# A change to a kernel

A Trainium2 kernel in raw Bass. Each change is traced through the code before it is run; then its result is given, and at the end why.

## The inputs

From the reference program:

~~~python
kernel_name = 'mk_adaln_d1_jaxref_r4_5c3852'
~~~

The reference program's inputs, by name, type and shape:

~~~text
L0_attn_x: float32 [2, 4096, 256]
L0_attn_time_maa_x: float32 [256]
L0_attn_time_maa: float32 [4, 1, 1, 256]
L0_attn_maa_w1: float32 [128, 256]
L0_attn_maa_w2: float32 [4, 32, 256]
L0_attn_decay_w1: float32 [64, 256]
L0_attn_decay_w2: float32 [64, 256]
L0_attn_aaa_w1: float32 [16, 256]
L0_attn_aaa_w2: float32 [16, 256]
L0_attn_kkk_w1: float32 [16, 256]
L0_attn_kkk_w2: float32 [16, 256]
L0_attn_gate_w1: float32 [128, 256]
L0_attn_gate_w2: float32 [128, 256]
L0_attn_ma_w1: float32 [16, 256]
L0_attn_ma_w2: float32 [16, 256]
L0_attn_mk_w1: float32 [16, 256]
L0_attn_mk_w2: float32 [16, 256]
L0_attn_time_decay: float32 [256]
L0_attn_time_faaaa: float32 [256]
L0_attn_time_aaaaa: float32 [256]
L0_attn_time_misc_a: float32 [256]
L0_attn_time_misc_k: float32 [256]
L0_attn_Wr: float32 [256, 256]
L0_attn_Wk: float32 [256, 256]
L0_attn_Wv: float32 [256, 256]
L0_attn_Wo: float32 [256, 256]
L0_attn_ln_w: float32 [256]
L0_attn_ln_b: float32 [256]
L0_ffn_wqkv: float32 [2, 256, 1536]
L0_ffn_q_scale: float32 [2, 64]
L0_ffn_k_scale: float32 [2, 64]
L0_ffn_wo: float32 [2, 512, 256]
L0_ffn_ln_g: float32 [2, 256]
L0_ffn_ln_b: float32 [2, 256]
L0_ffn_w1: float32 [2, 256, 1364]
L0_ffn_b1: float32 [2, 1364]
L0_ffn_w2: float32 [2, 682, 256]
L0_ffn_b2: float32 [2, 256]
L0_c: float32 [2, 256]
L0_wmod: float32 [256, 1536]
~~~

## The kernel

This version passes the check below. Parts that the changes do not touch are left out, as marked.

~~~python
import math
import concourse.bass as bass
from concourse import mybir
from contextlib import ExitStack
F32 = mybir.dt.float32
BF16 = mybir.dt.bfloat16
ALU = mybir.AluOpType
ACT = mybir.ActivationFunctionType
AX = mybir.AxisListType
P = 128
NB = 2
C = 256
CC = C // P
HS = 16
CH = 16
NCH = P // CH
# ... lines 17 to 43 left out
        self.sem, self.step, self.ahead = sem, step, ahead
    def after(self, unit, back=0):
        return (unit + (self.ahead + 1 - back)) * self.step
def signals(nc, ctx, names, streams, tag, ahead=START):
    out = {}
    for item in names.split():
        name, _, step = item.partition(":")
        made = [Signal(ctx.enter_context(nc.semaphore(f"{tag}_{name}{b}")), int(step or 1), ahead) for b in range(streams)]
        out[name] = made
    return out
def start_signals(nc, plain, *tables):
    with nc.Block() as block:
        @block.gpsimd
        def _(pool):
            for sem in plain:
                pool.sem_clear(sem)
            for table in tables:
                for made in table.values():
                    for s in made:
                        pool.sem_clear(s.sem)
                        pool.sem_inc(s.sem, s.ahead * s.step)
def setup_stage(nc, persist, a):
    modc, rows, constant = persist["modc"], persist["rows"], persist["const"]
    with ExitStack() as ctx:
        sb = lambda n, s, d=F32: ctx.enter_context(nc.sbuf_tensor(n, s, d))
        sem = lambda n: ctx.enter_context(nc.semaphore(n))
# ... lines 70 to 82 left out
        pm = ctx.enter_context(nc.psum_tensor("pmod", [P, 512], F32))
        pr = [ctx.enter_context(nc.psum_tensor(f"prow{k}", [P, 512], F32)) for k in range(2)]
# ... lines 85 to 151 left out
def mix_stage(nc, persist, a, T):
# ... lines 153 to 155 left out
    with ExitStack() as ctx:
        sb = lambda n, s, d=F32: [ctx.enter_context(nc.sbuf_tensor(f"{n}{b}", s, d)) for b in range(NB)]
        wp = ctx.enter_context(nc.sbuf_tensor("mixw", [P, ncols], F32))
        ones16 = ctx.enter_context(nc.sbuf_tensor("ones16", [P, P], F32))
        bonus = ctx.enter_context(nc.sbuf_tensor("bonus", [P, CC, P], F32))
        resets = ctx.enter_context(nc.sbuf_tensor("resets", [P, CC * P], F32))
# ... lines 162 to 170 left out
        gam, gami, gamp = (sb(n, full) for n in ("gam", "gami", "gamp"))
        kkn, aa, ba, m1, pq, kf, k2, k3, rk3 = (sb(n, full) for n in ("kkn", "aa", "ba", "m1", "pq", "kf", "k2", "k3", "rk3"))
        cm = sb("cm", [P, NCH, 2, CC, 2, CH])
        bk = sb("bk", [P, 2, CC, P])
# ... lines 175 to 177 left out
        pause = ctx.enter_context(nc.sbuf_tensor("pause", [P, NB], F32))
        bank = [[ctx.enter_context(nc.psum_tensor(f"mx{n}{b}", [P, 512], F32)) for n in "ABCD"] for b in range(NB)]
        S = signals(nc, ctx, "x_in:16 stats mean_var ln_var rstd xn xT carry h xx mix lo lo_tanh pm01 pm23 tm01 tm23 xm01 xm23 hidden rk_ps v_ps "
                    "hidden_sb rk_sb v_sb da_ps mm_ps g_ps kk_ps zb gates g_sb kk sq norm_ps clamped ln_norm inv_norm "
                    "abs_z exp_z ln_z min_z log_sig sig mk wm ek cum cprev gam gami gamp kkn a_t q_t aa ba b_t m1 pq kf "
                    "k2 k3 k_t rk3 rk_ps2 rkv gl vT_ps vT bkT_ps bkT bk_cm stored:48 t_stored:128", NB, "mx")
        s_w, s_c = ctx.enter_context(nc.semaphore("mx_w")), ctx.enter_context(nc.semaphore("mx_c"))
        start_signals(nc, (s_w, s_c), S)
# ... lines 186 to 188 left out
        chunks = lambda t: t.rearrange("p g (c t) -> p c g t", t=CH)
        by_head = lambda t, x: t[:, :, x].rearrange("t h g i -> t g h i")
        vc = lambda name, c: vec[:, VECS.index(name), c:c + 1]
        with nc.Block() as block:
            @block.sync
            def _(sp):
# ... lines 195 to 201 left out
                def window(i, more):
                    for b in range(NB):
                        sp.wait_ge(S["a_t"][b].sem, S["a_t"][b].after(i))
                        sp.wait_ge(S["q_t"][b].sem, S["q_t"][b].after(i))
                        sp.wait_ge(S["bk_cm"][b].sem, S["bk_cm"][b].after(i))
                        sp.dma_start(a["cm"][bass.ds(i, 1), :, :, :, b].rearrange("o p c x g y t -> (o p) (c x) (g y t)"),
                                     cm[b][:].rearrange("p c x g y t -> p (c x) (g y t)")).then_inc(S["stored"][b].sem, 16)
# ... lines 209 to 233 left out
            def _(dve):
                def window(i, more):
# ... lines 236 to 247 left out
                        dve.wait_ge(S["v_ps"][b].sem, S["v_ps"][b].after(i, 1))
                        nc.vector.tensor_tensor(xm[b][:, 2:4], tm[b][:, 2:4], h[b][:, :, 1:P + 1].unsqueeze(1).broadcast_to([P, 2, CC, P]),
                                                ALU.add).then_inc(S["xm23"][b].sem, 1)
                    for b in range(NB):
                        dve.wait_ge(S["kk_ps"][b].sem, S["kk_ps"][b].after(i))
                        dve.wait_ge(S["rk_sb"][b].sem, S["rk_sb"][b].after(i))
                        nc.vector.tensor_tensor(kk[b][:], bank[b][0][:, 0:C].rearrange("p (c t) -> p c t", c=CC), k[b][:],
                                                ALU.add).then_inc(S["kk"][b].sem, 1)
                    for b in range(NB):
                        dve.wait_ge(S["zb"][b].sem, S["zb"][b].after(i))
                        nc.vector.tensor_scalar(nm[b][:], zb[b][:], 0.0, None, ALU.min).then_inc(S["min_z"][b].sem, 1)
                        dve.wait_ge(S["gates"][b].sem, S["gates"][b].after(i))
                        nc.vector.tensor_scalar(mkp[b][:], tmk[b][:], 0.5, 0.5, ALU.mult, ALU.add).then_inc(S["mk"][b].sem, 1)
                        nc.vector.tensor_scalar(aa[b][:], ta[b][:], -0.5, -0.5, ALU.mult, ALU.add).then_inc(S["aa"][b].sem, 1)
                        nc.vector.tensor_scalar(m1[b][:], tma[b][:], -1.0, None, ALU.add).then_inc(S["m1"][b].sem, 1)
                        dve.wait_ge(S["norm_ps"][b].sem, S["norm_ps"][b].after(i))
                        nc.vector.tensor_scalar(nn[b][:], bank[b][0][:, C:2 * C].rearrange("p (c t) -> p c t", c=CC), 1e-24, None,
                                                ALU.max).then_inc(S["clamped"][b].sem, 1)
                        dve.wait_ge(S["m1"][b].sem, S["m1"][b].after(i))
                        nc.vector.scalar_tensor_tensor(out=pq[b][:], in0=ta[b][:], scalar=-1.0, in1=m1[b][:], op0=ALU.add,
                                                       op1=ALU.mult).then_inc(S["pq"][b].sem, 1)
                    if more:
                        for b in range(NB):
                            dve.wait_ge(S["x_in"][b].sem, S["x_in"][b].after(i + 1))
                            nc.vector.bn_stats(st[b][:], xt[b][:]).then_inc(S["stats"][b].sem, 1)
                    if more:
                        for b in range(NB):
                            dve.wait_ge(S["stats"][b].sem, S["stats"][b].after(i + 1))
                            dve.wait_ge(S["ln_var"][b].sem, S["ln_var"][b].after(i + 1, 1))
                            nc.vector.memset(pause[:, b:b + 1], 0.0)
                            nc.vector.bn_aggr(mv[b][:], st[b][:]).then_inc(S["mean_var"][b].sem, 1)
                    for b in range(NB):
                        dve.wait_ge(S["ln_z"][b].sem, S["ln_z"][b].after(i))
                        dve.wait_ge(S["min_z"][b].sem, S["min_z"][b].after(i))
                        nc.vector.tensor_tensor(L1[b][:], nm[b][:], lz[b][:], ALU.subtract).then_inc(S["log_sig"][b].sem, 1)
                        dve.wait_ge(S["pq"][b].sem, S["pq"][b].after(i))
                        nc.vector.tensor_scalar(kf[b][:], pq[b][:], -0.25, 1.0, ALU.mult, ALU.add).then_inc(S["kf"][b].sem, 1)
                    for b in range(NB):
                        dve.wait_ge(S["mk"][b].sem, S["mk"][b].after(i))
                        dve.wait_ge(S["log_sig"][b].sem, S["log_sig"][b].after(i))
                        nc.vector.scalar_tensor_tensor(out=wm[b][:], in0=L1[b][:], scalar=-0.5, in1=mkp[b][:], op0=ALU.add,
                                                       op1=ALU.mult).then_inc(S["wm"][b].sem, 1)
                        dve.wait_ge(S["kf"][b].sem, S["kf"][b].after(i))
                        nc.vector.tensor_tensor(k2[b][:], k[b][:], kf[b][:], ALU.mult).then_inc(S["k2"][b].sem, 1)
                    if more:
                        for b in range(NB):
                            dve.wait_ge(S["rstd"][b].sem, S["rstd"][b].after(i + 1))
                            dve.wait_ge(S["xT"][b].sem, S["xT"][b].after(i + 1, 1))
                            nc.vector.tensor_scalar(xn[b][:], xt[b][:], mv[b][:, 0:1], rstd[b][:], ALU.subtract, ALU.mult
                                                    ).then_inc(S["xn"][b].sem, 1)
                    for b in range(NB):
                        dve.wait_ge(S["sig"][b].sem, S["sig"][b].after(i))
                        nc.vector.tensor_tensor_scan(flat(cum[b]), resets[:], flat(sg[b]), 0.0, ALU.mult, ALU.add
                                                     ).then_inc(S["cum"][b].sem, 1)
                    for b in range(NB):
                        dve.wait_ge(S["inv_norm"][b].sem, S["inv_norm"][b].after(i))
                        nc.vector.tensor_tensor(kkn[b][:], kk[b][:], rn[b][:], ALU.mult).then_inc(S["kkn"][b].sem, 1)
                        dve.wait_ge(S["k2"][b].sem, S["k2"][b].after(i))
                        dve.wait_ge(S["ek"][b].sem, S["ek"][b].after(i))
                        nc.vector.tensor_tensor(k3[b][:], k2[b][:], ek[b][:], ALU.mult).then_inc(S["k3"][b].sem, 1)
                    if more:
                        for b in range(NB):
                            dve.wait_ge(S["h"][b].sem, S["h"][b].after(i + 1))
                            nc.vector.tensor_tensor(xx[b][:], h[b][:, :, 0:P], h[b][:, :, 1:P + 1], ALU.subtract
                                                    ).then_inc(S["xx"][b].sem, 1)
                    if more:
                        for b in range(NB):
                            dve.wait_ge(S["xx"][b].sem, S["xx"][b].after(i + 1))
                            dve.wait_ge(S["lo"][b].sem, S["lo"][b].after(i + 1, 1))
                            for c in range(CC):
                                last = nc.vector.scalar_tensor_tensor(out=mix[b][:, c, :], in0=xx[b][:, c, :], scalar=vc("maa_x", c),
                                                                      in1=h[b][:, c, 1:P + 1], op0=ALU.mult, op1=ALU.add)
                            last.then_inc(S["mix"][b].sem, 1)
                    for b in range(NB):
                        dve.wait_ge(S["stored"][b].sem, S["stored"][b].after(i, 1))
                        dve.wait_ge(S["kkn"][b].sem, S["kkn"][b].after(i))
                        dve.wait_ge(S["gamp"][b].sem, S["gamp"][b].after(i))
                        dve.wait_ge(S["bkT_ps"][b].sem, S["bkT_ps"][b].after(i, 1))
# ... lines 326 to 332 stand in the diff
                    for b in range(NB):
                        dve.wait_ge(S["rk_ps2"][b].sem, S["rk_ps2"][b].after(i))
                        nc.vector.tensor_tensor(gr[b][:, 1], bank[b][1][:, 0:C].rearrange("p (c t) -> p c t", c=CC), v[b][:],
                                                ALU.mult).then_inc(S["rkv"][b].sem, 1)
                dve.wait_ge(s_w, 48)
                for b in range(NB):
                    nc.vector.memset(h[b][:], 0.0)
                for c in range(CC):
                    last = nc.vector.tensor_scalar(bonus[:, c, :], ones16[:], vc("faaaa", c), None, ALU.mult)
                last.then_inc(s_c, 1)
                for b in range(NB):
                    dve.wait_ge(S["x_in"][b].sem, S["x_in"][b].after(0))
                    nc.vector.bn_stats(st[b][:], xt[b][:]).then_inc(S["stats"][b].sem, 1)
                for b in range(NB):
                    dve.wait_ge(S["stats"][b].sem, S["stats"][b].after(0))
                    dve.wait_ge(S["ln_var"][b].sem, S["ln_var"][b].after(0, 1))
                    nc.vector.memset(pause[:, b:b + 1], 0.0)
                    nc.vector.bn_aggr(mv[b][:], st[b][:]).then_inc(S["mean_var"][b].sem, 1)
                for b in range(NB):
                    dve.wait_ge(S["rstd"][b].sem, S["rstd"][b].after(0))
                    dve.wait_ge(S["xT"][b].sem, S["xT"][b].after(0, 1))
                    nc.vector.tensor_scalar(xn[b][:], xt[b][:], mv[b][:, 0:1], rstd[b][:], ALU.subtract, ALU.mult
                                            ).then_inc(S["xn"][b].sem, 1)
                for b in range(NB):
                    dve.wait_ge(S["h"][b].sem, S["h"][b].after(0))
                    nc.vector.tensor_tensor(xx[b][:], h[b][:, :, 0:P], h[b][:, :, 1:P + 1], ALU.subtract
                                            ).then_inc(S["xx"][b].sem, 1)
                for b in range(NB):
                    dve.wait_ge(S["xx"][b].sem, S["xx"][b].after(0))
                    dve.wait_ge(S["lo"][b].sem, S["lo"][b].after(0, 1))
                    for c in range(CC):
                        last = nc.vector.scalar_tensor_tensor(out=mix[b][:, c, :], in0=xx[b][:, c, :], scalar=vc("maa_x", c),
                                                              in1=h[b][:, c, 1:P + 1], op0=ALU.mult, op1=ALU.add)
                    last.then_inc(S["mix"][b].sem, 1)
                with dve.Fori(0, NW - 1) as i:
                    window(i, True)
                window(NW - 1, False)
            @block.gpsimd
            def _(pool):
                with pool.Fori(0, NW) as i:
                    for b in range(NB):
                        pool.wait_ge(S["tm01"][b].sem, S["tm01"][b].after(i))
                        pool.wait_ge(S["v_ps"][b].sem, S["v_ps"][b].after(i, 1))
                        nc.gpsimd.tensor_tensor(xm[b][:, 0:2], tm[b][:, 0:2], h[b][:, :, 1:P + 1].unsqueeze(1).broadcast_to([P, 2, CC, P]),
                                                ALU.add).then_inc(S["xm01"][b].sem, 1)
                    for b in range(NB):
                        pool.wait_ge(S["cum"][b].sem, S["cum"][b].after(i))
                        nc.gpsimd.tensor_tensor(cprev[b][:], cum[b][:], sg[b][:], ALU.subtract).then_inc(S["cprev"][b].sem, 1)
                    for b in range(NB):
                        pool.wait_ge(S["kkn"][b].sem, S["kkn"][b].after(i))
                        pool.wait_ge(S["aa"][b].sem, S["aa"][b].after(i))
                        nc.gpsimd.tensor_tensor(ba[b][:], kkn[b][:], aa[b][:], ALU.mult).then_inc(S["ba"][b].sem, 1)
                        pool.wait_ge(S["k3"][b].sem, S["k3"][b].after(i))
                        nc.gpsimd.tensor_tensor(rk3[b][:], r[b][:], k3[b][:], ALU.mult).then_inc(S["rk3"][b].sem, 1)
                        pool.wait_ge(S["gam"][b].sem, S["gam"][b].after(i))
                        pool.wait_ge(S["stored"][b].sem, S["stored"][b].after(i, 1))
                        nc.gpsimd.tensor_tensor(cm[b][:, :, 0, :, 1, :], chunks(r[b][:]), chunks(gam[b][:]), ALU.mult).then_inc(S["q_t"][b].sem, 1)
# ... lines 390 to 399 stand in the diff
                    for b in range(NB):
                        act.wait_ge(S["lo"][b].sem, S["lo"][b].after(i))
                        act.wait_ge(S["pm23"][b].sem, S["pm23"][b].after(i, 1))
                        nc.scalar.activation(lot[b][:], bank[b][0][:, 0:P], ACT.Tanh).then_inc(S["lo_tanh"][b].sem, 1)
                def window(i, more):
                    for b in range(NB):
                        act.wait_ge(S["hidden"][b].sem, S["hidden"][b].after(i))
                        act.wait_ge(S["kk_ps"][b].sem, S["kk_ps"][b].after(i, 1))
                        act.wait_ge(S["g_ps"][b].sem, S["g_ps"][b].after(i, 1))
                        nc.scalar.activation(th_w[b][0:64, :], bank[b][1][0:64, 0:P], ACT.Tanh)
                        nc.scalar.copy(th_w[b][64:128, :], bank[b][1][64:128, 0:P])
                        nc.scalar.activation(th_g[b][:], bank[b][1][:, P:2 * P], ACT.Tanh)
                        nc.scalar.activation(th_k[b][0:64, :], bank[b][1][0:64, 2 * P:3 * P], ACT.Tanh)
                        nc.scalar.copy(th_k[b][64:128, :], bank[b][1][64:128, 2 * P:3 * P]).then_inc(S["hidden_sb"][b].sem, 1)
                        act.wait_ge(S["rk_ps"][b].sem, S["rk_ps"][b].after(i))
                        act.wait_ge(S["q_t"][b].sem, S["q_t"][b].after(i, 1))
                        act.wait_ge(S["k2"][b].sem, S["k2"][b].after(i, 1))
                        nc.scalar.copy(flat(r[b]), bank[b][0][:, 0:C])
                        nc.scalar.copy(flat(k[b]), bank[b][0][:, C:2 * C]).then_inc(S["rk_sb"][b].sem, 1)
                        act.wait_ge(S["v_ps"][b].sem, S["v_ps"][b].after(i))
                        act.wait_ge(S["rkv"][b].sem, S["rkv"][b].after(i, 1))
                        nc.scalar.copy(flat(v[b]), bank[b][2][:, 0:C]).then_inc(S["v_sb"][b].sem, 1)
                    for b in range(NB):
                        act.wait_ge(S["da_ps"][b].sem, S["da_ps"][b].after(i))
                        act.wait_ge(S["pq"][b].sem, S["pq"][b].after(i, 1))
                        act.wait_ge(S["aa"][b].sem, S["aa"][b].after(i, 1))
                        act.wait_ge(S["abs_z"][b].sem, S["abs_z"][b].after(i, 1))
                        for c in range(CC):
                            last = nc.scalar.activation(zb[b][:, c, :], bank[b][3][:, c * P:(c + 1) * P], ACT.Identity, bias=vc("decay", c))
                        last.then_inc(S["zb"][b].sem, 1)
                        for c in range(CC):
                            nc.scalar.activation(ta[b][:, c, :], bank[b][3][:, C + c * P:C + (c + 1) * P], ACT.Tanh, scale=0.5,
                                                 bias=half[:, 0, c:c + 1])
                        act.wait_ge(S["mm_ps"][b].sem, S["mm_ps"][b].after(i))
                        for c in range(CC):
                            nc.scalar.activation(tma[b][:, c, :], bank[b][1][:, c * P:(c + 1) * P], ACT.Tanh, scale=0.5,
                                                 bias=half[:, 1, c:c + 1])
                        for c in range(CC):
                            last = nc.scalar.activation(tmk[b][:, c, :], bank[b][1][:, C + c * P:C + (c + 1) * P], ACT.Tanh, scale=0.5,
                                                        bias=half[:, 2, c:c + 1])
                        last.then_inc(S["gates"][b].sem, 1)
                    act.preload_act_table_set(LN_EXP)
                    for b in range(NB):
                        act.wait_ge(S["kk"][b].sem, S["kk"][b].after(i))
                        nc.scalar.activation(sq[b][:], kk[b][:], ACT.Square).then_inc(S["sq"][b].sem, 1)
                        act.wait_ge(S["g_ps"][b].sem, S["g_ps"][b].after(i))
                        act.wait_ge(S["stored"][b].sem, S["stored"][b].after(i, 1))
                        nc.scalar.copy(gr[b][:, 0].rearrange("p c t -> p (c t)"), bank[b][2][:, 0:C]).then_inc(S["g_sb"][b].sem, 1)
                        act.wait_ge(S["vT_ps"][b].sem, S["vT_ps"][b].after(i))
                        act.wait_ge(S["t_stored"][b].sem, S["t_stored"][b].after(i, 1))
                        nc.scalar.copy(by_head(vt[b], 0), bank[b][2][:, C:2 * C].rearrange("t (g h i) -> t g h i", g=CC, h=HP)).then_inc(S["vT"][b].sem, 1)
                        act.wait_ge(S["zb"][b].sem, S["zb"][b].after(i))
                        nc.scalar.activation(az[b][:], zb[b][:], ACT.Abs).then_inc(S["abs_z"][b].sem, 1)
                    if more:
                        for b in range(NB):
                            act.wait_ge(S["mean_var"][b].sem, S["mean_var"][b].after(i + 1))
                            nc.scalar.activation(lnv[b][:], mv[b][:, 1:2], ACT.Ln, bias=const[:, 0:1]).then_inc(S["ln_var"][b].sem, 1)
                            act.wait_ge(S["ln_var"][b].sem, S["ln_var"][b].after(i + 1))
                            act.wait_ge(S["xn"][b].sem, S["xn"][b].after(i + 1, 1))
                            nc.scalar.activation(rstd[b][:], lnv[b][:], ACT.Exp, scale=-0.5).then_inc(S["rstd"][b].sem, 1)
                    for b in range(NB):
                        act.wait_ge(S["abs_z"][b].sem, S["abs_z"][b].after(i))
                        nc.scalar.activation(ez[b][:], az[b][:], ACT.Exp, scale=-1.0).then_inc(S["exp_z"][b].sem, 1)
                    for b in range(NB):
                        act.wait_ge(S["exp_z"][b].sem, S["exp_z"][b].after(i))
                        nc.scalar.activation(lz[b][:], ez[b][:], ACT.Ln, bias=const[:, 1:2]).then_inc(S["ln_z"][b].sem, 1)
                    for b in range(NB):
                        act.wait_ge(S["clamped"][b].sem, S["clamped"][b].after(i))
                        nc.scalar.activation(az[b][:], nn[b][:], ACT.Ln, scale=LNSCALE).then_inc(S["ln_norm"][b].sem, 1)
                        act.wait_ge(S["log_sig"][b].sem, S["log_sig"][b].after(i))
                        nc.scalar.activation(sg[b][:], L1[b][:], ACT.Exp).then_inc(S["sig"][b].sem, 1)
                    for b in range(NB):
                        act.wait_ge(S["ln_norm"][b].sem, S["ln_norm"][b].after(i))
                        nc.scalar.activation(rn[b][:], az[b][:], ACT.Exp, scale=-0.5, bias=const[:, 2:3]).then_inc(S["inv_norm"][b].sem, 1)
                        act.wait_ge(S["wm"][b].sem, S["wm"][b].after(i))
                        nc.scalar.activation(ek[b][:], wm[b][:], ACT.Exp).then_inc(S["ek"][b].sem, 1)
                    if more:
                        for b in range(NB):
# ... lines 478 to 487 left out
                    for b in range(NB):
# ... lines 489 to 491 left out
                        nc.scalar.activation(gami[b][:], cum[b][:], ACT.Exp, scale=KAPPA).then_inc(S["gami"][b].sem, 1)
# ... lines 493 to 525 left out
            def _(pe):
# ... lines 527 to 545 left out
                def window(i, more):
# ... lines 547 to 604 left out
                        for b in range(NB):
                            pe.wait_ge(S["mix"][b].sem, S["mix"][b].after(i + 1))
                            project(bank[b][0][:, 0:P], "maa1", 0, P, mix[b]).then_inc(S["lo"][b].sem, 1)
                    for b in range(NB):
                        A, B, Cb, D = bank[b]
                        pe.wait_ge(S["rk3"][b].sem, S["rk3"][b].after(i))
                        pe.wait_ge(S["gates"][b].sem, S["gates"][b].after(i))
                        for c in range(CC):
                            last = mm(B[:, c * P:(c + 1) * P], bonus[:, c, :], rk3[b][:, c, :], start=True, stop=True)
                        last.then_inc(S["rk_ps2"][b].sem, 1)
                    if more:
                        mixtures(i + 1)
                    for b in range(NB):
                        A, B, Cb, D = bank[b]
                        pe.wait_ge(S["b_t"][b].sem, S["b_t"][b].after(i))
                        pe.wait_ge(S["k_t"][b].sem, S["k_t"][b].after(i))
                        pe.wait_ge(S["clamped"][b].sem, S["clamped"][b].after(i))
                        pe.wait_ge(S["rkv"][b].sem, S["rkv"][b].after(i))
                        for g in range(CC):
                            nc.tensor.transpose(A[:, C + g * P:C + (g + 1) * P], bk[b][:, 0, g], ident[:])
                        for g in range(CC):
                            last = nc.tensor.transpose(B[:, C + g * P:C + (g + 1) * P], bk[b][:, 1, g], ident[:])
                        last.then_inc(S["bkT_ps"][b].sem, 1)
                pe.wait_ge(s_w, 48)
                pe.wait_ge(s_c, 1)
                for b in range(NB):
                    A, B, Cb, D = bank[b]
                    pe.wait_ge(S["xn"][b].sem, S["xn"][b].after(0))
                    pe.wait_ge(S["clamped"][b].sem, S["clamped"][b].after(0, 1))
                    pe.wait_ge(S["kk"][b].sem, S["kk"][b].after(0, 1))
                    for c in range(CC):
                        last = nc.tensor.transpose(A[:, c * P:(c + 1) * P], xn[b][:, c * P:(c + 1) * P], ident[:])
                    last.then_inc(S["xT"][b].sem, 1)
                for b in range(NB):
                    pe.wait_ge(S["mix"][b].sem, S["mix"][b].after(0))
                    project(bank[b][0][:, 0:P], "maa1", 0, P, mix[b]).then_inc(S["lo"][b].sem, 1)
                mixtures(0)
                with pe.Fori(0, NW - 1) as i:
                    window(i, True)
                window(NW - 1, False)
def scan_stage(nc, persist, a, T):
    NU = 2 * (T // P)
    UC = NCH // 2
    BG = NB * CC
    LEAD = 4
    const, ident = persist["const"], persist["ident"]
    with ExitStack() as ctx:
        sb = lambda n, s: ctx.enter_context(nc.sbuf_tensor("sc_" + n, s, F32))
        early = sb("early", [P, UC, 2, NB, CC, 2, CH])
        late = [sb(f"late{k}", [P, UC, NB, CC, 2, CH]) for k in range(2)]
        tok = [sb(f"tok{k}", [P, UC, NB, 2, CC, HS]) for k in range(2)]
        gl = [sb(f"gl{k}", [P, NB, CC, UC]) for k in range(2)]
        v = [sb(f"v{c}", [P, NB, CC, HS]) for c in range(UC)]
        bx, kx = ([sb(f"{n}{k}", [P, BG, HQ, CH]) for k in range(2)] for n in ("bx", "kx"))
        ax, qx, bT, kT = ([sb(f"{n}{c}", [P, BG, HQ, CH]) for c in range(UC)] for n in ("ax", "qx", "bT", "kT"))
        att = [sb(f"att{k}", [P, UC, BG, 4, CH]) for k in range(2)]
        part = [sb(f"part{k}", [P, UC, BG, 4, CH]) for k in range(2)]
        tt = [sb(f"tt{k}", [P, UC, BG, CH]) for k in range(2)]
        d_ak, d_t, d_qb, d_qk = ([sb(f"{n}{k}", [P, BG, HQ, CH]) for k in range(2)] for n in ("d_ak", "d_t", "d_qb", "d_qk"))
        prob = [sb(f"prob{k}", [P, CH, CH]) for k in range(2)]
        sol = [sb(f"sol{k}", [P, CH, CH]) for k in range(2)]
        step_ = sb("step", [P, CH * CH])
        causal, headmask, eye = sb("causal", [P, 2, CH]), sb("headmask", [P, HQ]), sb("eye", [P, CH, CH])
        state = [sb(f"state{k}", [P, BG, HS]) for k in range(2)]
        p_sb, sa_sb, s_sum = sb("p", [P, BG, HS]), sb("sa", [P, BG, HS]), sb("ssum", [P, BG, HS])
        y = [sb(f"y{k}", [P, UC, BG, HS]) for k in range(2)]
        dev, ysq = (sb(n, [P, UC * BG, HS]) for n in ("dev", "ysq"))
        yn = sb("yn", [P, CC, NCH, NB, HS])
        mean, mean16, var, lnv, rs = (sb(n, [P, UC * BG]) for n in ("mean", "mean16", "var", "lnv", "rs"))
        ps = lambda n: ctx.enter_context(nc.psum_tensor("sc_" + n, [P, 512], F32))
        P_ps, SA_ps, S_ps = (ps(n) for n in ("P", "SA", "S"))
        Y_ps, AB_ps = ([ps(f"{n}{k}") for k in range(2)] for n in ("Y", "AB"))
        first16 = lambda bank: bank[:].rearrange("p (q r i) -> p q r i", q=BG, i=HS)[:, :, 0, :]
        S = signals(nc, ctx, "bk_x ab_ps att_sb ax_x kT_x d_ak d_t d_qk d_qb p_ps p_sb sa_ps sa_sb s_ps s_sum s_sb y_ps y_sb",
                    1, "sc", ahead=LEAD)
        S = {k_: v_[0] for k_, v_ in S.items()}
        slot = signals(nc, ctx, "early_in:16 v_in:16", UC, "sl")
        Hf = signals(nc, ctx, "late_in:32 gl_in:16 part_in:16 tt_in:16 att_out:16 part_out:16 prob_in:16 solved inv_out:16 "
# ... lines 683 to 690 stand in the diff
        def first_chunk(w, k):
            return w * NCH + k * UC
        def bg(t):
            return t.rearrange("p b g i -> p (b g) i")
        def halfwise(engine, unit):
            unit(0, 0)
            unit(0, 1)
            unit(1, 0)
            with engine.Fori(1, NU // 2 - 3) as i:
                unit(i, 1)
                unit(i + 1, 0)
            for u in range(NU - 5, NU):
                unit(u // 2, u % 2)
        def exists(w, k, units):
            return not isinstance(w, int) or 2 * w + k + units < NU
        with nc.Block() as block:
            @block.sync
            def _(sp):
                sp.dma_start(causal[:], a["causal"]).then_inc(s_c, 16)
                sp.dma_start(headmask[:], a["headmask"]).then_inc(s_c, 16)
                sp.dma_start(eye[:], a["eye16"][:, 0]).then_inc(s_c, 16)
                def freed(name, n):
                    if not isinstance(n, int) or n >= 0:
                        sp.wait_ge(S[name].sem, S[name].after(n))
                def load_early(w, k, c):
                    sp.wait_ge(S["ab_ps"].sem, S["ab_ps"].after(first_chunk(w, k) + c, UC))
                    sp.dma_start(early[:, c].rearrange("p x b g y t -> p (x b g y t)"),
                                 a["cm"][bass.ds(w, 1), :, k * UC + c].rearrange("o p x b g y t -> (o p) (x b g y t)")
# ... lines 719 to 724 stand in the diff
                def load_late(w, k):
                    freed("kT_x", first_chunk(w, k) - 1 - UC)
                    sp.dma_start(late[k][:].rearrange("p c b g y t -> p c (b g y t)"),
                                 a["cm"][bass.ds(w, 1), :, k * UC:(k + 1) * UC, 0].rearrange("o p c b g y t -> (o p) c (b g y t)")
                                 ).then_inc(Hf["late_in"][k].sem, 16)
                    sp.dma_start(tok[k][:].rearrange("p c b x g i -> p (c b) (x g i)"),
                                 a["tok"][bass.ds(w, 1), :, k * UC:(k + 1) * UC, :, 1:3].rearrange("o p c b x g i -> (o p) (c b) (x g i)")
                                 ).then_inc(Hf["late_in"][k].sem, 16)
                def load_gl(w, k):
                    freed("s_sb", first_chunk(w, k) - 1 - UC)
                    sp.dma_start(gl[k][:].rearrange("p b g c -> p (b g) c"),
                                 a["gl"][bass.ds(w, 1), :, :, :, k * UC:(k + 1) * UC].rearrange("o p b g c -> (o p) (b g) c")
                                 ).then_inc(Hf["gl_in"][k].sem, 16)
                def load_part(w, k):
                    sp.wait_ge(Hf["part_out"][k].sem, Hf["part_out"][k].after(w))
                    for name in ("d_ak", "d_qk", "d_qb"):
                        freed(name, first_chunk(w, k) - 1 - UC)
                    sp.dma_start(part[k][:].rearrange("p c q z t -> p (c q z t)"),
                                 a["part"][bass.ds(w * 2 + k, 1)].rearrange("o p n -> (o p) n")).then_inc(Hf["part_in"][k].sem, 16)
                def pose(w, k):
                    u = bass.ds(w * 2 + k, 1)
                    sp.wait_ge(S["att_sb"].sem, S["att_sb"].after(first_chunk(w, k) + UC - 1))
                    sp.dma_start(a["att"][u].rearrange("o (c q) h m t -> (o h m) c q t", c=UC), att[k][:, :, :, 0, :]
                                 ).then_inc(Hf["att_out"][k].sem, 16)
                    sp.dma_start(a["part"][u].rearrange("o p n -> (o p) n"), att[k][:].rearrange("p c q z t -> p (c q z t)")
                                 ).then_inc(Hf["part_out"][k].sem, 16)
                def load_problem(w, k):
                    sp.wait_ge(Hf["att_out"][k].sem, Hf["att_out"][k].after(w))
                    sp.wait_ge(Hf["solved"][k].sem, Hf["solved"][k].after(w, 1))
                    sp.dma_start(prob[k][:], a["att"][bass.ds(w * 2 + k, 1)].rearrange("o q h m t -> (o q h) m t")
                                 ).then_inc(Hf["prob_in"][k].sem, 16)
                def store_solution(w, k):
                    sp.wait_ge(Hf["solved"][k].sem, Hf["solved"][k].after(w))
                    sp.dma_start(a["inv"][bass.ds(w * 2 + k, 1)].rearrange("o q h m t -> (o q h) m t"), sol[k][:]
                                 ).then_inc(Hf["inv_out"][k].sem, 16)
                def load_t(w, k):
                    sp.wait_ge(Hf["inv_out"][k].sem, Hf["inv_out"][k].after(w))
                    freed("d_t", first_chunk(w, k) - 1 - UC)
                    sp.dma_start(tt[k][:], a["inv"][bass.ds(w * 2 + k, 1)].rearrange("o (c q) h m t -> (o h m) c q t", c=UC)
                                 ).then_inc(Hf["tt_in"][k].sem, 16)
                def store_y(w, heads):
                    sp.wait_ge(Hf["yn"][1].sem, Hf["yn"][1].after(w))
                    for h in heads:
                        for b in range(NB):
                            sp.dma_start(a["y_tok"][b, bass.ds(w, 1), :, :, :, h].rearrange("o c t g i -> (o t) g c i"),
                                         yn[h * CH:(h + 1) * CH, :, :, b]).then_inc(y_out.sem, 16)
                for c in range(UC):
                    load_early(0, 0, c)
                for c in range(UC):
                    load_v(0, 0, c)
                load_late(0, 0)
                load_gl(0, 0)
                for c in range(UC):
                    load_early(0, 1, c)
                pose(0, 0)
                load_problem(0, 0)
                for c in range(UC):
                    load_early(1, 0, c)
                pose(0, 1)
                load_problem(0, 1)
                for c in range(UC):
                    load_early(1, 1, c)
                pose(1, 0)
                store_solution(0, 0)
                load_part(0, 0)
                load_t(0, 0)
                for c in range(UC):
                    load_early(2, 0, c)
                load_problem(1, 0)
                pose(1, 1)
                store_solution(0, 1)
                def unit(w, k):
                    heads = (range(HP // 2, HP) if k else range(HP // 2)) if not isinstance(w, int) or w > 0 else range(0)
                    if exists(w, k, 1):
                        n1 = shift(w, k, 1)
                        load_late(*n1)
                        load_part(*n1)
# ... lines 802 to 823 left out
            def _(pool):
# ... lines 825 to 827 left out
                def prepare(w, k, c):
                    m = first_chunk(w, k) + c
                    pool.wait_ge(slot["early_in"][c].sem, slot["early_in"][c].after(w * 2 + k))
# ... lines 831 to 846 left out
                pool.wait_ge(s_c, 48)
# ... lines 848 to 862 left out
            def _(pe):
                mm = nc.tensor.matmul
                halves = (slice(0, QH), slice(QH, P))
                def products(m, c):
                    pe.wait_ge(S["bk_x"].sem, S["bk_x"].after(m))
                    pe.wait_ge(S["att_sb"].sem, S["att_sb"].after(m, 2))
                    pe.sem_inc(s_pass, 1)
# ... lines 870 to 884 left out
                def value_part(n, c, u):
                    pe.wait_ge(slot["v_in"][c].sem, slot["v_in"][c].after(u))
                    pe.wait_ge(S["d_ak"].sem, S["d_ak"].after(n))
                    pe.wait_ge(S["p_sb"].sem, S["p_sb"].after(n, 1))
                    pe.sem_inc(s_pass, 1)
                    stacked(P_ps, d_ak[c % 2], bg(v[c][:]), True, False)
                def chunk(u, c, more, ahead):
# ... lines 892 to 896 left out
                    pe.sem_inc(s_pass, 1)
                    stacked(P_ps, ax[c], s_in, False, True).then_inc(S["p_ps"].sem, 1)
                    pe.wait_ge(S["y_sb"].sem, S["y_sb"].after(n, 2))
                    pe.sem_inc(s_pass, 1)
                    stacked(Y, qx[c], s_in, True, False)
                    pe.wait_ge(S["d_qk"].sem, S["d_qk"].after(n))
                    pe.sem_inc(s_pass, 1)
# ... lines 904 to 907 left out
                    pe.sem_inc(s_pass, 1)
                    stacked(SA_ps, d_t[c % 2], p_sb, True, True).then_inc(S["sa_ps"].sem, 1)
                    pe.wait_ge(S["kT_x"].sem, S["kT_x"].after(n))
                    pe.sem_inc(s_pass, 1)
# ... lines 912 to 915 left out
                    pe.sem_inc(s_pass, 1)
                    stacked(S_ps, bT[c], sa_sb, False, True).then_inc(S["s_ps"].sem, 1)
                    pe.wait_ge(S["d_qb"].sem, S["d_qb"].after(n))
                    pe.sem_inc(s_pass, 1)
# ... lines 920 to 924 left out
                pe.wait_ge(s_state, 1)
# ... lines 926 to 933 left out
            def _(act):
# ... lines 935 to 980 left out
                act.wait_ge(s_c, 48)
# ... lines 982 to 990 left out
            def _(dve):
                dve.wait_ge(s_c, 48)
                nc.vector.memset(state[0][:], 0.0).then_inc(s_state, 1)
# ... lines 994 to 1015 left out
                def solve(w, k, m0, m1):
                    x = sol[k]
                    if m0 == 0:
                        dve.wait_ge(Hf["prob_in"][k].sem, Hf["prob_in"][k].after(w))
                        dve.wait_ge(Hf["inv_out"][k].sem, Hf["inv_out"][k].after(w, 1))
                        nc.vector.tensor_copy(x[:], eye[:]).then_inc(s_chain, 1)
                        chain[0] += 1
                    for m in range(m0, m1):
                        rows, cols = m + 1, CH - 1 - m
                        prod = step_[:, 0:rows * cols].rearrange("p (r t) -> p r t", r=rows)
                        dve.wait_ge(s_chain, chain[0])
                        nc.vector.tensor_tensor(prod, prob[k][:, m:m + 1, m + 1:CH].broadcast_to([P, rows, cols]),
                                                x[:, 0:rows, m:m + 1].broadcast_to([P, rows, cols]), ALU.mult).then_inc(s_chain, 1)
                        chain[0] += 1
                        dve.wait_ge(s_chain, chain[0])
                        ins = nc.vector.tensor_tensor(x[:, 0:rows, m + 1:CH], x[:, 0:rows, m + 1:CH], prod, ALU.add)
                        if m < CH - 2:
                            ins.then_inc(s_chain, 1)
                            chain[0] += 1
                        else:
                            ins.then_inc(Hf["solved"][k].sem, 1)
                            dve.sem_clear(s_chain)
# ... lines 1038 to 1101 left out
def gate_stage(nc, persist, a, T):
# ... lines 1103 to 1106 left out
    with ExitStack() as ctx:
        sb = lambda n, s: [ctx.enter_context(nc.sbuf_tensor(f"ga_{n}{k}", s, F32)) for k in range(len(streams))]
        wo = ctx.enter_context(nc.sbuf_tensor("ga_wo", [P, CC, C], F32))
        wos = [ctx.enter_context(nc.sbuf_tensor(f"ga_wos{b}", [P, CC, C], F32)) for b in range(NB)]
        zero = ctx.enter_context(nc.sbuf_tensor("ga_zero", [P, CC, 1], F32))
        pause = ctx.enter_context(nc.sbuf_tensor("ga_pause", [P, len(streams)], F32))
# ... lines 1113 to 1116 left out
        bank = [[ctx.enter_context(nc.psum_tensor(f"ga{n}{k}", [P, 512], F32)) for n in "AB"] for k in range(len(streams))]
        S = signals(nc, ctx, "y_in:16 gr_in:16 x_in:16 yT yl z1 z out_ps xa stats mean_var ln_var rstd xn xT h0 xa_out:16 h0_out:16",
                    len(streams), "ga")
        s_c, s_ws, s_zero = (ctx.enter_context(nc.semaphore(f"ga_{n}")) for n in ("const", "wos", "zero"))
        start_signals(nc, (s_c, s_ws, s_zero), S)
        each = lambda: enumerate(streams)
        with nc.Block() as block:
            @block.sync
            def _(sp):
                sp.dma_start(wo[:], a["wo_attn"]).then_inc(s_c, 16)
# ... lines 1127 to 1191 left out
            def _(dve):
                nc.vector.memset(zero[:], 0.0).then_inc(s_zero, 1)
                dve.wait_ge(s_c, 16)
# ... lines 1195 to 1248 left out
def local_stage(nc, persist, a, T, layer):
# ... lines 1250 to 1255 left out
    with ExitStack() as ctx:
        one = lambda n, s, d=F32: ctx.enter_context(nc.sbuf_tensor(f"l{layer}_{n}", s, d))
# ... lines 1258 to 1280 left out
        bank = [[ctx.enter_context(nc.psum_tensor(f"l{layer}{n}{s}", [P, 512], F32)) for n in "ABCD"] for s in range(NB)]
        sems = {n: ctx.enter_context(nc.semaphore(f"l{layer}_{n}")) for n in ("w", "set", "prep", "bias", "zero")}
        R = signals(nc, ctx, "tab", 1, f"l{layer}r")
        S = signals(nc, ctx, "q_ps k_ps v_ps qsq ksq v_sb ss_q ss clamped ln_n rn rq8 kn qm qr k12 kr qT_ps kT_ps qT kT "
                    "mask0 wo_ps carry x1 mean_ps dev dsq var_ps ln_v rstd hn w2_ps hout yT t1 "
                    "xa_in:16 outt out:16", 2, f"l{layer}")
# ... lines 1287 to 1290 left out
        I = [signals(nc, ctx, "h_in:8 rot_in:8", 2, f"l{layer}i{w}_") for w in range(2)]
# ... lines 1292 to 1335 left out
        with nc.Block() as block:
# ... lines 1337 to 1634 left out
            def _(pe):
# ... lines 1636 to 1646 left out
                def att(s, u, w, part):
# ... lines 1648 to 1672 left out
                    if part in ("scores", "values"):
# ... lines 1674 to 1687 left out
                        def turn(hp):
# ... lines 1689 to 1696 left out
                            for x in range(2):
                                for slot in range(2):
                                    at = (2 * x + slot) * P
                                    last_ = nc.tensor.transpose(turned(s, hp)[:, at:at + P], pn[s][:, 2 * hp + x, slot * P:(slot + 1) * P], ident[:])
                            last_.then_inc(Q["pt_ps"][s].sem, 1)
                        def values(hp):
# ... lines 1703 to 1705 left out
                            for slot in range(2):
                                for x in range(2):
                                    last_ = mm(bank[s][OUT[hp % 2]][x * DH:(x + 1) * DH, 0:P], V[s][:, slot, 2 * hp + x],
                                               pT[s][:, 2 * hp + x, slot], start=(slot == 0), stop=(slot == 1))
# ... lines 1710 to 1762 left out
def run_stages(nc, a, T, stages=("setup", "mix", "scan", "gate", "local0", "local1")):
    with ExitStack() as ctx:
        sb = lambda n, s: ctx.enter_context(nc.sbuf_tensor(n, s, F32))
# ... lines 1766 to 1787 left out
def lay_out(inp):
# ... lines 1789 to 1815 left out
    before, own = np.where(kx < q, neg, 0), np.where(kx > q, neg, 0)
# ... lines 1817 to 1844 left out
    return {k_: np.ascontiguousarray(v_) for k_, v_ in out.items()}
SCRATCH = lambda T: {
    "cm": [T // P, P, NCH, 2, NB, CC, 2, CH], "gr": [NB, T // P, P, 2 * CC * P], "gl": [T // P, P, NB, CC, NCH],
# ... lines 1848 to 1851 left out
def kernel(**inputs):
# ... lines 1853 to 1857 left out
    a = {n: nc.dram_tensor("in_" + n, v.shape, mybir.dt.from_np(v.dtype), kind="ExternalInput").ap() for n, v in arrays.items()}
    a.update({n: nc.dram_tensor("scratch_" + n, s, F32, kind="Internal").ap() for n, s in SCRATCH(T).items()})
    a["out"] = nc.dram_tensor("out_0", [NB, T, C], F32, kind="ExternalOutput").ap()
    run_stages(nc, a, T)
    got = run_bass_kernel_spmd(nc, [{"in_" + n: v for n, v in arrays.items()}], core_ids=[0])
    return got.results[0]["out_0"]
~~~

## The check

Each version is built for the chip and then run in the instruction-level simulator with its race detector on. The run must end, and the outputs must be finite and agree with the reference within bounds. A version can fail by a data race, a semaphore race, a deadlock, NaN or inf, wrong values, a read of memory that it has not written, or a refusal by the build. The simulator fills memory that was never written with NaN and refuses most reads of bytes that still belong to an earlier tile.

## Change 1, to the kernel above

~~~diff
--- before.py
+++ after.py
@@ -326,7 +326,6 @@
                         nc.vector.tensor_tensor(cm[b][:, :, 0, :, 0, :], chunks(kkn[b][:]), chunks(gamp[b][:]), ALU.mult).then_inc(S["a_t"][b].sem, 1)
                         dve.wait_ge(S["k3"][b].sem, S["k3"][b].after(i))
                         dve.wait_ge(S["gami"][b].sem, S["gami"][b].after(i))
-                        dve.wait_ge(S["bk_cm"][b].sem, S["bk_cm"][b].after(i, 1))
                         nc.vector.tensor_tensor(bk[b][:, 1], k3[b][:], gami[b][:], ALU.mult).then_inc(S["k_t"][b].sem, 1)
                         dve.wait_ge(S["ba"][b].sem, S["ba"][b].after(i))
                         nc.vector.tensor_tensor(bk[b][:, 0], ba[b][:], gami[b][:], ALU.mult).then_inc(S["b_t"][b].sem, 1)
@@ -390,10 +389,10 @@
                         nc.gpsimd.tensor_copy(gl[b][:], gam[b][:].rearrange("p g (c t) -> p g c t", t=CH)[:, :, :, CH - 1]
                                               ).then_inc(S["gl"][b].sem, 1)
                     for b in range(NB):
-                        pool.wait_ge(S["k_t"][b].sem, S["k_t"][b].after(i))
-                        nc.gpsimd.tensor_copy(cm[b][:, :, 1, :, 1, :], chunks(bk[b][:, 1]))
-                        pool.wait_ge(S["b_t"][b].sem, S["b_t"][b].after(i))
-                        nc.gpsimd.tensor_copy(cm[b][:, :, 1, :, 0, :], chunks(bk[b][:, 0])).then_inc(S["bk_cm"][b].sem, 1)
+                        pool.wait_ge(S["gami"][b].sem, S["gami"][b].after(i))
+                        nc.gpsimd.tensor_tensor(cm[b][:, :, 1, :, 1, :], chunks(k3[b][:]), chunks(gami[b][:]), ALU.mult)
+                        nc.gpsimd.tensor_tensor(cm[b][:, :, 1, :, 0, :], chunks(ba[b][:]), chunks(gami[b][:]), ALU.mult
+                                                ).then_inc(S["bk_cm"][b].sem, 1)
             @block.scalar
             def _(act):
                 def low_rank(i):
@@ -683,8 +682,9 @@
                      "sum mean dev ysq var lnv rs yn", 2, "sh")
         Wn = signals(nc, ctx, "y_out:256", 1, "sw")
         y_out = Wn["y_out"][0]
-        s_c, s_chain, s_state, s_pass = (ctx.enter_context(nc.semaphore(n)) for n in ("sc_const", "sc_chain", "sc_state0", "sc_pass"))
-        start_signals(nc, (s_c, s_chain, s_state, s_pass), {k_: [v_] for k_, v_ in S.items()}, slot, Hf, Wn)
+        s_c, s_chain, s_state, s_pass, s_free = (ctx.enter_context(nc.semaphore(n)) for n in
+                                                 ("sc_const", "sc_chain", "sc_state0", "sc_pass", "sc_free"))
+        start_signals(nc, (s_c, s_chain, s_state, s_pass, s_free), {k_: [v_] for k_, v_ in S.items()}, slot, Hf, Wn)
         chain = [0]
         def shift(w, k, units):
             return w + (k + units) // 2, (k + units) % 2
@@ -719,6 +719,7 @@
                                  ).then_inc(slot["early_in"][c].sem, 16)
                 def load_v(w, k, c):
                     sp.wait_ge(S["y_ps"].sem, S["y_ps"].after(first_chunk(w, k) + c, UC))
+                    sp.sem_inc(s_free, 1)
                     sp.dma_start(v[c][:].rearrange("p b g i -> p b (g i)"),
                                  a["tok"][bass.ds(w, 1), :, k * UC + c, :, 0].rearrange("o p b g i -> (o p) b (g i)")
                                  ).then_inc(slot["v_in"][c].sem, 16)
~~~

### Trace

1. The diff in order.
 - DVE, hunk 1: the wait `S["bk_cm"].after(i, 1)` before the write of `bk[b][:, 1]` is gone.
 - Pool, hunk 2: the waits on `k_t` and `b_t` and the two copies out of `bk` are gone. In their place come a wait on `gami` and two multiplies, `k3*gami` and `ba*gami`, into `cm[b][:, :, 1, :, 1, :]` and `cm[b][:, :, 1, :, 0, :]`.
 - Scan stage, hunk 3: a new semaphore `s_free` is created and cleared with the others.
 - Scan stage, hunk 4: `sp.sem_inc(s_free, 1)` comes between the `y_ps` wait and the DMA of `load_v`.

2. Hunk 1: who still reads `bk` when DVE overwrites it? The Pool copies were one reader and no longer exist. The other reader is PE, `nc.tensor.transpose(..., bk[b][:, 0, g], ident[:])` and its twin, ending in `bkT_ps`. DVE keeps `dve.wait_ge(S["bkT_ps"][b].sem, ...after(i, 1))` ahead of both writes. At i=1 that needs the transposes of window 0, and at the last window those of NW-2. The removed wait protected nothing else in `bk`.

3. Did the removed wait also order something by transitivity? DVE writes `cm[..., 0, :, 0, :]` for `a_t` after `stored.after(i, 1)`. `stored` steps by 48, so all of its increments must have landed, and the `cm` store is issued only after `bk_cm`. That wait is the stronger one and remains.

4. Hunk 2, operands. `cm` is [P, NCH, 2, CC, 2, CH], so each output slice is [128, 8, 2, 16]. `chunks` turns [P, CC, P] into p c g t, [128, 8, 2, 16]. The `q_t` multiply already uses this form on Pool. All operands are SBUF and none is PSUM, so each is legal. The values also agree: `bk[:, 1]` is `k3*gami` and `bk[:, 0]` is `ba*gami`.

5. Hunk 2, who writes what is read in window i?
 - `gami` comes from ACT, `.then_inc(S["gami"][b].sem, 1)`; the new Pool wait is on exactly that count.
 - `k3` comes from DVE. Pool passed `pool.wait_ge(S["k3"][b].sem, S["k3"][b].after(i))` for both b in the preceding loop, before `rk3`.
 - `ba` comes from Pool itself: `nc.gpsimd.tensor_tensor(ba[b][:], kkn[b][:], aa[b][:], ALU.mult).then_inc(S["ba"][b].sem, 1)`. No Pool line waits on `S["ba"]`.

6. Is the read of `ba` ordered some other way? In the old code, Pool waited on `b_t`, and DVE produced `b_t` only after `dve.wait_ge(S["ba"][b].sem, S["ba"][b].after(i))`. That chain proved `ba` complete, and it went with the removed wait. Pool's waits after the `ba` issue at i=0, b=1 are now `k3`, `gam`, `stored` of window -1 (already met by the starting count) and `gami`.
 - `k3` comes from DVE after `k2` and `ek`, and no `ba` is in that chain.
 - `gam` and `gami` come from ACT. `gami` is an Exp of `cum`, a scan of `sg`. Some of the waits before it are in lines left out, but its data does not depend on `ba`, and the visible users of `ba` are DVE's `b_t` and the new multiply.
 - `k_t` and `b_t` are no longer waited on.
So no printed edge joins the completion of `ba` to its read on Pool. A middle trip and the last window are the same, one count higher.

7. Does program order on Pool close it? Several Pool instructions lie between (`rk3`, `q_t`, the `gl` copy). The Trainium skill's GPSIMD page says that consecutive Pool instructions are not a barrier between the Q7 cores, and its stale case is a read of partitions that a different core wrote. Here each core reads its own 16 partitions, so on silicon the read may well be right.

8. The check, however, judges declared ordering. This kernel gives semaphores to dependencies within one engine even with many instructions between. `mkp` is written by DVE with `mk` and read by DVE much later, behind `dve.wait_ge(S["mk"]...)`. `kkn` is waited on by DVE before DVE's own `a_t`. ACT waits on its own `zb` before Abs. Every step of `solve` waits on `s_chain`. The printed Pool code of the passing version had no read of its own output, so it never needed such a wait. The new multiply is the first, and it has none.

9. Do the new readers create write-after-read hazards? `k3` of window i+1 is written by DVE after `ek(i+1)`. ACT issues that after its own `act.wait_ge(S["stored"][b].sem, ...after(i, 1))`, which in window i+1 means that the `cm` store of window i landed, hence `bk_cm(i)` fired. `gami(i+1)` follows the same ACT wait. `ba(i+1)` waits on `kkn(i+1)`, which needs `inv_norm(i+1)`, again after it. All three are ordered.

10. Does Pool, running ahead without `b_t`, overwrite early? `ba(i+1)` follows `kkn(i+1)`, which DVE issues after `b_t(i)`. `rk3(i+1)` follows `k3(i+1)`, and that follows DVE's wait on `rk_ps2(i)`. `cm(i+1)` follows `stored`. The first multiply has no increment, but the second one's increment comes behind it on the same queue, as with the old pair of copies. These hold.

11. Is there a deadlock? `gami` depends on nothing after `bk_cm(i)`, as far as the printed lines show, and the removed waits only loosen the graph.

12. Hunks 3 and 4. `s_free` is cleared inside `start_signals`, in its own block, before the scan block. Only SP increments it and no printed line waits on it, the same pattern as `s_pass`. It sits after the `y_ps` wait and changes neither the DMA nor its count on `v_in`, so no wait can be met by it.

13. Weighing. The scan edits and the `bk` reuse look sound, and the values would be right. The fault is the Pool read of `ba[b]` after a Pool write with no wait on `S["ba"]`, present on every window and both streams. A detector that demands a semaphore within an engine, as the kernel's own waits suggest, should report a data race on `ba` in window 0. The remaining doubt is whether Pool's in-order issue is accepted as ordering.

Verdict before the run: it fails with a data race (chance of passing: 27 in 100).

### Result

The version failed with a data race.

~~~text
RaceCondition: Single-core race (core 0)
READ(ba0) without proper synchronization with prior op WRITE(ba0) which is Pool instruction #19, but this READ is only synchronized with Pool instructions through #17.
Prior Instruction I-1051 :  PL TensorTensor wait:S[mx_aa0]>=R[Pool_tmp_1035] out=[dt.float32@ba0_set:[[256, 128], [1, 256]]] in=[dt.float32@kkn0_set:[[256, 128], [1, 256]], dt.float32@aa0_set:[[256, 128], [1, 256]]] op=AluOpType.mult  update:S[mx_ba0]++1
Current Instruction I-1071 :  PL TensorTensor out=[dt.float32@cm0_set+64:[[1024, 128], [128, 8], [32, 2], [1, 16]]] in=[dt.float32@ba0_set:[[256, 128], [16, 8], [128, 2], [1, 16]], dt.float32@gami0_set:[[256, 128], [16, 8], [128, 2], [1, 16]]] op=AluOpType.mult  update:S[mx_bk_cm0]++1
~~~

## Trying a fix

Steps 5 to 8 found this fault: the `ba0` write, Pool instruction #19 with `mx_ba0`++1, is read by I-1071 for `cm0`, while that read is synchronized only through #17. The repair supplies Pool's wait on `S["ba"]`, for both streams.

~~~diff
--- before.py
+++ after.py
@@ -392,4 +392,5 @@
                         pool.wait_ge(S["gami"][b].sem, S["gami"][b].after(i))
                         nc.gpsimd.tensor_tensor(cm[b][:, :, 1, :, 1, :], chunks(k3[b][:]), chunks(gami[b][:]), ALU.mult)
+                        pool.wait_ge(S["ba"][b].sem, S["ba"][b].after(i))
                         nc.gpsimd.tensor_tensor(cm[b][:, :, 1, :, 0, :], chunks(ba[b][:]), chunks(gami[b][:]), ALU.mult
                                                 ).then_inc(S["bk_cm"][b].sem, 1)
~~~

The wait needs the count that window i's `ba` multiply brings, and that multiply stands earlier on the same queue, so it cannot deadlock. Before `ba` is incremented for window i+1, both Pool and DVE have passed their window i waits: Pool's stands ahead of that multiply on its own queue, and `kkn` of i+1 follows DVE's `b_t`. The later overwrites of `k3`, `gami` and `ba` come behind `stored`, hence behind `bk_cm`. A hidden race in left-out lines or around `s_free` remains possible but unlikely. Chance of passing: 91 in 100.

The patched version passed the check.

The run confirms that the wait on `S["ba"]` closes the race, with no second fault behind it in the simulator; the patched version was not run on a chip. The patch cures the fault by adding the one missing order. It keeps every hunk of the change and gives up only Pool's freedom to start the `ba*gami` multiply before `ba` is complete. No single hunk, `s_free` included, was tested alone.

## Why change 1 failed

The deciding rule is the check's own, shown by its message: a read after a write on the same Pool queue needs a proven completion, and issue order does not count. Before the change the wait on `b_t` carried that proof for `ba` back to Pool through DVE, and Pool's copies read only `bk`.

On a chip harm is unlikely, though not run. Both instructions cover 128 partitions from the same start, so each Q7 core reads what it wrote itself, and the stale read that the Trainium skill's GPSIMD page describes needs a different core.

The trace in hindsight. Step 6 decided it, and step 8 rightly judged that the check would want a semaphore within the Pool queue.

Step 6 rested partly on left-out ACT lines for what `gam` and `gami` wait on; the message closes that, since the waits before the read left `ba` unproven. The result also settles step 13's doubt: Pool's in-order issue is not accepted as ordering. The patched version keeps the `bk` reuse, the overwrites of `k3`, `gami` and `ba`, and the `s_free` edit, and its pass agrees with steps 2, 9, 10 and 12 in the simulator. Step 7's guess about silicon stays open.

To carry over. When an instruction on a compute engine is to read a buffer that the same engine wrote, find the wait or explicit drain that proves that write complete. A wait removed in the same change, even one on another engine's product, may have been the only proof.
